# A change to a kernel

A Trainium2 kernel in raw Bass. Each change is traced through the code before it is run; then its result is given, and at the end why.

## The inputs

From the reference program:

~~~python
kernel_name = 'mk_xattn_seq_d1_seqx_r8_1af5b7'
_drawn_inputs = setup_inputs
def setup_inputs(seed: int=0):
    np.random.seed(seed)
    _w = jnp.asarray
    def _rec_inputs():
        import jax
        import jax.numpy as jnp
        _rk = jax.random.key(seed)
        x = -0.0002928 + 1 * jax.random.normal(jax.random.fold_in(_rk, 1), (16, 100, 128), jnp.float32)
        _lenS = 100 - jax.random.randint(jax.random.fold_in(_rk, 7), (16,), 0, max(1, 100 // 4) + 1, jnp.int32)
        _lenS2 = 1444 - jax.random.randint(jax.random.fold_in(_rk, 8), (16,), 0, max(1, 1444 // 4) + 1, jnp.int32)
        _ctx_1024P = jax.random.normal(jax.random.fold_in(_rk, 11), (16, 16, 128), jnp.float32)
        _ctx_1024c = jax.random.dirichlet(jax.random.fold_in(_rk, 511), 0.3 * jnp.ones((16,), jnp.float32), (16, 1444))
        _ctx_1024t = jnp.einsum('bsk,bkd->bsd', _ctx_1024c, _ctx_1024P)
        _ctx_1024t = _ctx_1024t * jax.lax.rsqrt(jnp.mean(jnp.square(_ctx_1024t)) + 1e-12) * 0.953939
        ctx_1024 = -1.39393e-06 + 0.999914 * (_ctx_1024t + 0.3 * jax.random.normal(jax.random.fold_in(_rk, 611), (16, 1444, 128), jnp.float32))
        return (x, ctx_1024)
    x, ctx_1024 = _rec_inputs()
    def _L0_xattn_setup():
        import jax, jax.numpy as jnp
        import numpy as np
        NUM_HEADS = 16
        NEG = jnp.float32(-2 ** 32 + 1)
        key = jax.random.key(seed)
        ks = jax.random.split(key, 6)
        B, S, D = (2, 256, 128)
        init = (2.0 / (D + D)) ** 0.5
        return {'queries': jax.random.normal(ks[0], (B, S, D), jnp.float32), 'keys': jax.random.normal(ks[1], (B, S, D), jnp.float32), 'values': jax.random.normal(ks[2], (B, S, D), jnp.float32), 'Wq': jax.random.normal(ks[3], (D, D), jnp.float32) * init, 'bq': jnp.zeros((D,), jnp.float32), 'Wk': jax.random.normal(ks[4], (D, D), jnp.float32) * init, 'bk': jnp.zeros((D,), jnp.float32), 'Wv': jax.random.normal(ks[5], (D, D), jnp.float32) * init, 'bv': jnp.zeros((D,), jnp.float32)}
    _L0_xattn_all = _L0_xattn_setup()
    _L0_xattn_in = {k: v for k, v in _L0_xattn_all.items() if k in ('Wq', 'bq', 'Wk', 'bk', 'Wv', 'bv')}
    del _L0_xattn_all
    return {'x': x, 'ctx_1024': ctx_1024, 'L0_xattn_Wq': _L0_xattn_in['Wq'], 'L0_xattn_bq': _L0_xattn_in['bq'], 'L0_xattn_Wk': _L0_xattn_in['Wk'], 'L0_xattn_bk': _L0_xattn_in['bk'], 'L0_xattn_Wv': _L0_xattn_in['Wv'], 'L0_xattn_bv': _L0_xattn_in['bv']}
def setup_inputs(seed=0):
    import zlib
    import numpy as np
    out = dict(_drawn_inputs(seed))
    spreads = {'L0_xattn_bq': (0.0, 0.8), 'L0_xattn_bk': (0.0, 2.0), 'L0_xattn_bv': (0.0, 0.1)}
    factors = {}
    for name, (base, spread) in spreads.items():
        noise = np.random.default_rng([zlib.crc32(name.encode()), seed]).standard_normal(out[name].shape)
        drawn = base * np.exp(spread * noise) if base else spread * noise
        out[name] = jnp.asarray(drawn.astype(out[name].dtype))
    for name, factor in factors.items():
        out[name] = (out[name] * factor).astype(out[name].dtype)
    return out
~~~

## The kernel

This version passes the check below. Parts that the changes do not touch are left out, as marked.

~~~python
from contextlib import ExitStack
import concourse.bass as bass
from concourse import mybir
F32 = mybir.dt.float32
F32R = mybir.dt.float32r
I32 = mybir.dt.int32
ALU = mybir.AluOpType
ACT = mybir.ActivationFunctionType
AX = mybir.AxisListType
P = 128
BANK = 512
SLOTS = 4
HEADS = 16
QUAD = 4
PAIR = 2
VCOLS = 32
TILE = 64
SCORE_SLOTS = 3
PROB_SLOTS = 6
LEAD = 3
BOUND_LIMIT = 60.0
DEN_FLOOR = 1e-30
WARM_UPS = 9
NEG = float(2 ** 32)
# ... lines 25 to 36 left out
):
    B, SQ, D = x.shape
    SK = ctxT.shape[2]
    DH = D // HEADS
    SCALE = 1.0 / DH ** 0.5
    KT = -(-SK // P)
    SKP = KT * P
    QUADS = HEADS // QUAD
    PAIRS = HEADS // PAIR
    HALVES = 2
    HALF_PAIRS = PAIRS // HALVES
    HALF_QUADS = QUADS // HALVES
    UNITS = KT * HALVES
    TILES = P // TILE
    TILE_HEADS = QUAD // TILES
    TCOLS = TILE_HEADS * SQ
    QCOLS = QUAD * SQ
    PCOLS = PAIR * SQ
    VW = D + 1
    VGROUP = 3
    VGROUPS = KT // VGROUP
    KCHUNKS = SKP // BANK
    QB = 4
    QGROUPS = B // QB
    assert D == P and DH * QUAD == 32 and VGROUP * VW <= BANK and HALF_PAIRS * VCOLS == P
    assert UNITS % SCORE_SLOTS == 0 and UNITS % PROB_SLOTS == 0 and B % 2 == 0 and B % QB == 0
    assert LEAD == SCORE_SLOTS and UNITS % LEAD == 0
    assert QB * SQ <= BANK and 2 * QB * SQ <= SK and QGROUPS <= QUADS and QCOLS <= BANK and HALVES * PCOLS <= BANK
    EARLY_UNITS = VGROUPS // HALF_QUADS
    CYCLE = LEAD
    CYCLES = UNITS // CYCLE
    Q_BANKS = (0, 5, 6, 7)
    K_BANKS = (1, 2, 3)
    V_BANKS = (0, 1, 2, 3)
    Q_SPREAD_BANK = 4
    K_SPREAD_BANKS = (4, 5, 6, 7)
    assert SLOTS * DH == 32 and TILES in (1, HALF_QUADS) and HALF_QUADS * QCOLS == HALF_PAIRS * PCOLS
    REPLICAS = SLOTS * QUADS
    Q_HIGH, Q_LOW, K_HIGH, K_LOW = range(4)
    ctx = ExitStack()
    with ctx:
        def sb(name, shape, dt=F32):
            return ctx.enter_context(nc.sbuf_tensor(name, shape, dt))
        def sem(name):
            return ctx.enter_context(nc.semaphore(name))
# ... lines 82 to 89 left out
        ident = sb("ident", [P, P])
# ... lines 91 to 105 left out
        keep = sb("keep", [P, KT])
        values = sb("values", [P, 2, KT, PAIRS, VCOLS])
        probs = sb("probs", [P, PROB_SLOTS, HALF_QUADS, QCOLS])
        o_sb = sb("o_sb", [P, HALVES * PCOLS])
        inv_den = sb("inv_den", [SQ, HALVES * PAIR, HALF_PAIRS])
        o_norm = sb("o_norm", [SQ, D])
        x_sb = sb("x_sb", [SQ, B, D])
        q_sum = sb("q_sum", [SQ, B])
        q_mask = sb("q_mask", [SQ, B])
# ... lines 115 to 124 left out
        g_mask = probs[:].rearrange("p a b c -> p (a b c)")[:, 0:SKP]
        g_scores = probs[:].rearrange("p a b c -> p (a b c)")[0:SQ, SKP:2 * SKP]
        g_probsT = values[:, 1].rearrange("p a b c -> p (a b c)")[:, 0:KT * P].rearrange("p (n q) -> p n q", q=P)
        g_query = o_sb[:, 0:SQ]
        g_out = o_norm
        g_stat = sb("g_stat", [SQ, 4])
        xT_sb = values[:, 1].rearrange("p a b c -> p (a b c)")[:, 0:B * SQ]
        q_high = k_parts[:, 1, 0:QGROUPS, 0:QB * SQ]
        q_low = k_parts[:, 1, 0:QGROUPS, QB * SQ:2 * QB * SQ]
        psum = ctx.enter_context(nc.psum_tensor("psum", [P, SCORE_SLOTS * HALF_QUADS + 2, BANK], F32))
        scores_ps = psum[:, 0:SCORE_SLOTS * HALF_QUADS, :].rearrange("p (a b) c -> p a b c", b=HALF_QUADS)
        o_ps = psum[:, SCORE_SLOTS * HALF_QUADS, :]
        work_ps = psum[:, SCORE_SLOTS * HALF_QUADS + 1, :]
        first_xT_loaded = sem("first_xT_loaded")
        xT_loaded = sem("xT_loaded")
        wq_loaded = sem("wq_loaded")
        bq_loaded = sem("bq_loaded")
# ... lines 142 to 147 left out
        pads_zeroed = sem("pads_zeroed")
# ... lines 149 to 161 left out
        first_k_selected = sem("first_k_selected")
        first_k_spread = sem("first_k_spread")
        q_replicated = sem("q_replicated")
        q_masked = sem("q_masked")
        first_projected = sem("first_projected")
        first_evacuated = sem("first_evacuated")
        work_filled = sem("work_filled")
        work_free = sem("work_free")
# ... lines 170 to 181 left out
        o_copied = sem("o_copied")
        den_read = sem("den_read")
        den_inverted = sem("den_inverted")
        o_half_normed = sem("o_half_normed")
        out_ready = sem("out_ready")
        out_stored = sem("out_stored")
        bound_made = sem("bound_made")
# ... lines 189 to 192 left out
        path_chosen = sem("path_chosen")
        g_loaded = sem("g_loaded")
# ... lines 195 to 207 left out
        g_out_made = sem("g_out_made")
        g_stored = sem("g_stored")
        FIRST_WORKS = KCHUNKS + VGROUPS + KCHUNKS
        WORKS = VGROUPS + 1 + KCHUNKS
        def works_before(b):
            if isinstance(b, int) and b == 0:
                return 0
            skipped = KCHUNKS if isinstance(b, int) and b == B - 1 else 0
            return FIRST_WORKS + WORKS * (b - 1) - skipped
        def pairs_loop(eng, first, last, body):
            with nc.Fori(0, (last - first) // 2, engines=[eng.engine], hint_back_edge=True) as i:
                for k in range(2):
                    body(first + k + 2 * i, (first + k) % 2)
        def general_path(eng, body, after=lambda: None):
            eng.wait_ge(path_chosen, 1)
            passed = eng.value_load(bounded[0:1, 0:1], min_val=0, max_val=B)
            with eng.If(passed < B):
                with nc.Fori(0, B, engines=[eng.engine]) as b:
                    body(b)
                after()
        def row(ap, b):
            return ap[b] if isinstance(b, int) else ap[bass.ds(b, 1)].rearrange("a p n -> (a p) n")
        def x_rows(b):
            return x_sb[:, b, :] if isinstance(b, int) else x_sb[:, bass.ds(b, 1), :].rearrange("q a d -> q (a d)")
        block = ctx.enter_context(nc.Block())
        @block.sync
        def _(sp):
            def load_keys(b, parity):
                sp.dma_start(keyT[:, parity, 0:SK], row(ctxT, b)).then_inc(key_loaded[parity], 16)
            def replicate(parity, source, slots):
                for t in range(QUADS):
                    for s in slots:
                        sp.dma_start(k_parts[s:P:SLOTS, parity, t, 0:SK].bitcast(F32),
                                     source[t:P:QUADS, :].bitcast(F32)).then_inc(k_replicated, 16)
            def spread_keys(b, parity):
                sp.wait_ge(k_high_ready, b + 1)
                replicate(parity, k_high, (0, 2))
                sp.wait_ge(k_low_ready, b + 1)
                replicate(parity, k_low, (1, 3))
            def store(b):
                sp.wait_ge(out_ready, b + 1)
                sp.dma_start(row(out, b), x_rows(b)).then_inc(out_stored, 16)
            sp.dma_start(wk_sb[:], Wk).then_inc(wk_loaded, 16)
            for c in range(KCHUNKS):
                end = min((c + 1) * BANK, SK)
# ... lines 253 to 258 left out
            for ready, count, source, slots in ((q_relued, 2 * QGROUPS, q_high, (0, 1)), (q_split, 3, q_low, (2, 3))):
                sp.wait_ge(ready, count)
                for t in range(QUADS):
                    for n in slots:
                        sp.dma_start(
                            query_rep[n:P:SLOTS, t, :].rearrange("p (g n) -> p g n", n=QB * SQ).bitcast(F32),
                            source[t:P:QUADS].bitcast(F32)).then_inc(q_replicated, 16)
            sp.wait_ge(first_evacuated, KCHUNKS + VGROUPS)
            load_keys(2, 0)
            sp.wait_ge(first_q_selected, 1)
            sp.wait_ge(q_replicated, 16 * REPLICAS)
            spread_keys(1, 1)
            sp.wait_ge(work_filled, KCHUNKS + VGROUPS)
            load_keys(3, 1)
            sp.wait_ge(scores_ready, UNITS)
            spread_keys(2, 0)
            def batch(b, parity, load=True, spread=True):
                if load:
                    sp.wait_ge(work_filled, works_before(b) + VGROUPS)
                    load_keys(b + 3, 1 - parity)
                if spread:
                    sp.wait_ge(scores_ready, UNITS * (b + 1))
                    spread_keys(b + 2, parity)
                store(b - 1)
            pairs_loop(sp, 1, B - 3, batch)
            batch(B - 3, (B - 3) % 2, load=False)
            store(B - 3)
            store(B - 2)
            store(B - 1)
            sp.wait_ge(out_stored, 16 * B)
            def general(b):
                sp.dma_start(x_rows(b), row(x, b)).then_inc(g_loaded, 16)
                sp.dma_start(keyT[:, 0, 0:SK], row(ctxT, b)).then_inc(g_loaded, 16)
                sp.wait_ge(g_out_made, b + 1)
                sp.dma_start(row(out, b), g_out[:]).then_inc(g_stored, 16)
            general_path(sp, general, lambda: sp.wait_ge(g_stored, 16 * B))
        @block.gpsimd
        def _(pool):
            selected = selectors[:].bitcast(F32)
            nc.gpsimd.memset(selected, 0.0).then_inc(selecting, 1)
            pool.wait_ge(selecting, 1)
            for kind, copies in ((Q_HIGH, slice(0, 2)), (Q_LOW, slice(2, 4)),
# ... lines 301 to 319 left out
            pool.wait_ge(ident_ready, 2)
            nc.gpsimd.memset(values[:, 0, :, :, PAIR * DH + 1:], 0.0).then_inc(values_zeroed, 1)
            nc.gpsimd.memset(k_parts[:, :, :, SK:SKP].bitcast(F32), 0.0).then_inc(pads_zeroed, 1)
            pool.wait_ge(q_projected, QGROUPS)
            nc.gpsimd.memset(values[:, 1, :, :, PAIR * DH + 1:], 0.0).then_inc(values_zeroed, 1)
        @block.scalar
        def _(act):
# ... lines 327 to 358 left out
            def batch(b, parity):
                for u in range(UNITS):
                    act.wait_ge(scores_ready, UNITS * b + u + 1)
                    if not isinstance(b, int) or b > 0 or u >= PROB_SLOTS:
                        act.wait_ge(pv_done, UNITS * b + u + 1 - PROB_SLOTS)
                    nc.scalar.activation(probs[:, u % PROB_SLOTS], scores_ps[:, u % SCORE_SLOTS, :, 0:QCOLS],
                                         ACT.Exp, scale=SCALE).then_inc(probs_ready, 1)
# ... lines 366 to 368 left out
            def general(b):
                with nc.Fori(0, HEADS, engines=[act.engine]) as h:
                    n = b * HEADS + h
                    act.wait_ge(g_masked, 4 * n + 4)
                    nc.scalar.activation(g_scores[:, 0:SK], g_scores[:, 0:SK], ACT.Exp, bias=g_stat[:, 1:2],
                                         accum_out=g_stat[:, 2:3]).then_inc(g_exped, 1)
            general_path(act, general)
        @block.tensor
        def _(pe):
            def work(index):
                if not isinstance(index, int) or index > 0:
                    pe.wait_ge(work_free, index)
# ... lines 381 to 389 left out
                    mm = nc.tensor.matmul(bank[m:m + VCOLS, n * VW:(n + 1) * VW],
                                          keyT[:, parity, at + m:at + m + VCOLS], wv_sb[:], start=True, stop=True)
                return mm
            def transpose_outputs():
                for n in range(HALVES * PAIR):
                    mm = nc.tensor.transpose(work_ps[0:SQ, n * P:(n + 1) * P], o_sb[:, n * SQ:(n + 1) * SQ],
                                             ident[:])
                return mm
            def prepare(b, parity, k, index):
                if k == 0:
                    pe.wait_ge(key_loaded[parity], 8 * (b - parity) + 16 * parity)
                work(index)
                if k < KCHUNKS:
                    mm = project_keys(work_ps, parity, k)
                else:
                    for n in range(VGROUP):
                        mm = project_values(work_ps, parity, k - KCHUNKS, n)
                mm.then_inc(work_filled, 1)
# ... lines 408 to 428 left out
            def value_products(b, parity, u):
                kt, half = divmod(u, HALVES)
                if u == 0:
                    pe.wait_ge(v_ready, (KT + 1) * (b + 1))
                    if not isinstance(b, int) or b > 0:
                        pe.wait_ge(o_copied, b)
                pe.wait_ge(probs_ready, UNITS * b + u + 1)
                for c in range(HALF_PAIRS):
                    n, tile = divmod(c, TILES)
                    mm = nc.tensor.matmul(
                        o_ps[c * VCOLS:(c + 1) * VCOLS, half * PCOLS:(half + 1) * PCOLS],
                        values[:, parity, kt, half * HALF_PAIRS + c, :],
                        probs[:, u % PROB_SLOTS, tile, n * PCOLS:(n + 1) * PCOLS],
                        start=(u == 0), stop=(kt == KT - 1), skip_group_check=True)
                mm.then_inc(pv_done, 1)
            NEXT, AFTER = 1, 2
            OUTPUTS = (-1, 0)
            KEYS = tuple((c, AFTER) for c in range(KCHUNKS))
            VALUES = tuple((KCHUNKS + g, NEXT) for g in range(VGROUPS))
            SIDE_WORK = tuple((step,) for step in VALUES + KEYS + (OUTPUTS,))
            FIRST_SIDE_WORK = (((0, NEXT), (1, NEXT)), ((2, NEXT),), *((step,) for step in VALUES), KEYS[0:2], KEYS[2:])
            LAST_SIDE_WORK = ((), (OUTPUTS,)) + ((),) * (CYCLES - 2)
            assert CYCLES == len(SIDE_WORK) == len(FIRST_SIDE_WORK) == len(LAST_SIDE_WORK)
            def batch(b, parity, first=False, last=False, keys=True):
                used = works_before(b)
                side = FIRST_SIDE_WORK if first else LAST_SIDE_WORK if last else SIDE_WORK
                def next_scores(u):
                    if u < UNITS:
                        scores(b, parity, u)
                    elif not last:
                        scores(b + 1, 1 - parity, u - UNITS)
                def side_work(step):
                    nonlocal used
                    k, ahead = step
                    if step == OUTPUTS:
                        work(used)
                        pe.wait_ge(o_copied, b)
                        transpose_outputs().then_inc(work_filled, 1)
                        used = used + 1
                    elif keys or ahead == NEXT:
                        prepare(b + ahead, (parity + ahead) % 2, k, used)
                        used = used + 1
                for cycle in range(CYCLES):
                    units = range(cycle * CYCLE, (cycle + 1) * CYCLE)
                    for step in side[cycle][:-1]:
                        side_work(step)
                    for u in units:
                        next_scores(u + LEAD)
                    for step in side[cycle][-1:]:
                        side_work(step)
                    if last and cycle == CYCLES // 2:
                        check_batches(used)
                    if last and cycle == CYCLES // 2 + 1:
                        count_batches()
                    for u in units:
                        value_products(b, parity, u)
                return used
# ... lines 486 to 558 left out
            batch(B - 3, (B - 3) % 2)
            batch(B - 2, (B - 2) % 2, keys=False)
            used = batch(B - 1, 1, last=True)
            pe.wait_ge(path_chosen, 1)
            pe.wait_ge(o_copied, B)
            transpose_outputs().then_inc(work_filled, 1)
            def general(b):
                pe.wait_ge(g_loaded, 32 * (b + 1))
                for c in range(KCHUNKS):
                    nc.tensor.matmul(psum[:, c, :], wk_mixed[:], keyT[:, 0, c * BANK:(c + 1) * BANK],
                                     start=True, stop=True)
                    nc.tensor.matmul(psum[:, KCHUNKS + c, :], ones[:], keyT[:, 0, c * BANK:(c + 1) * BANK],
                                     start=True, stop=True).then_inc(g_projected, 1)
                pe.wait_ge(g_keys_made, 3 * (b + 1))
                for kt in range(KT):
                    c, n = divmod(kt, BANK // P)
                    nc.tensor.matmul(psum[:, c, n * P:(n + 1) * P], keyT[:, 0, kt * P:(kt + 1) * P],
                                     wv_sb[:, 0:D], start=True, stop=True).then_inc(g_values_projected, 1)
                with nc.Fori(0, HEADS, engines=[pe.engine]) as h:
                    n = b * HEADS + h
                    pe.wait_ge(g_prepared, 2 * (b + 1))
                    pe.wait_ge(g_query_made, n + 1)
                    for c in range(KCHUNKS):
                        mm = nc.tensor.matmul(psum[0:SQ, c, :], g_query, g_keys[:, c * BANK:(c + 1) * BANK],
                                              start=True, stop=True)
                    mm.then_inc(g_scored, 1)
                    pe.wait_ge(g_exped, n + 1)
                    for kt in range(KT):
                        c, m = divmod(kt, BANK // P)
                        mm = nc.tensor.transpose(psum[:, KCHUNKS + c, m * P:m * P + SQ],
                                                 g_scores[:, kt * P:(kt + 1) * P], ident[0:SQ, 0:SQ])
                    mm.then_inc(g_transposed, 1)
                    pe.wait_ge(g_copied, n + 1)
                    for kt in range(KT):
                        mm = nc.tensor.matmul(work_ps[0:SQ, 0:DH], g_probsT[:, kt, 0:SQ],
                                              g_values[:, kt, bass.ds(h * DH, DH)],
                                              start=(kt == 0), stop=(kt == KT - 1))
                    mm.then_inc(g_summed, 1)
            general_path(pe, general)
        @block.vector
        def _(dve):
            v = nc.vector
            def read_keys(b, c, index, before=True):
                end = min((c + 1) * BANK, SK)
                filled, free, bank = (work_filled, work_free, work_ps) if before else \
                    (first_projected, first_evacuated, psum[:, K_BANKS[c], :])
                if c == 0 and before:
                    dve.wait_ge(k_high_ready, b)
                    dve.wait_ge(k_cent_ready, b)
                dve.wait_ge(filled, index + 1)
                v.tensor_scalar(k_raw[:, c * BANK:end], bank[:, 0:end - c * BANK], bk_sb[:], None,
                                ALU.add, ALU.max, accum_out=k_chunk_max[:, c:c + 1]).then_inc(free, 1)
# ... lines 611 to 623 left out
            def bound_scores(b, parity):
                at = slice(b, b + 1) if isinstance(b, int) else bass.ds(b, 1)
                v.tensor_tensor(bound_terms[:, at], k_max[:, parity:parity + 1], q_max[:, at], ALU.mult
                                ).then_inc(bound_made, 1)
            def finish_values(b, parity, g, index, before=True):
                rows = slice(g * VGROUP, (g + 1) * VGROUP)
                filled, free, bank = (work_filled, work_free, work_ps) if before else \
                    (first_projected, first_evacuated, psum[:, V_BANKS[g], :])
                dve.wait_ge(filled, index + 1)
                work = bank[:, 0:VGROUP * VW].rearrange("p (n w) -> p n w", w=VW)
                v.tensor_scalar(keep[:, rows], work[:, :, D], 0.0, None, ALU.not_equal).then_inc(keep_ready, 1)
                v.tensor_tensor(v_biased[:, g % 2], work[:, :, 0:D],
                                bv_sb[:].unsqueeze(1).to_broadcast([P, VGROUP, D]), ALU.add
                                ).then_inc(free, 1)
                dve.wait_ge(keep_ready, VGROUPS * b + g + 1)
                dve.wait_ge(free, index + 1)
                for n in range(VGROUP):
                    kt = g * VGROUP + n
                    v.tensor_scalar(values[:, parity, kt, :, 0:PAIR * DH],
                                    v_biased[:, g % 2, n].rearrange("p (a w) -> p a w", w=PAIR * DH),
                                    0.0, keep[:, kt:kt + 1], ALU.max, ALU.mult).then_inc(v_ready, 1)
            def finish_keep(b, parity):
                v.tensor_copy(values[:, parity, :, :, PAIR * DH],
                              keep[:].unsqueeze(2).to_broadcast([P, KT, PAIRS])).then_inc(v_ready, 1)
                at = slice(b, b + 1) if isinstance(b, int) else bass.ds(b, 1)
                v.tensor_reduce(kept_keys[:, at], keep[:], AX.X, ALU.add).then_inc(kept_counted, 1)
            def spread_queries(b, parity):
                src = query_rep[:, :, b * SQ:(b + 1) * SQ] if isinstance(b, int) else \
                    query_rep[:, :, bass.ds(b * SQ, SQ)]
                for t in range(QUADS):
                    ins = v.tensor_tensor(
                        query_bd[:, parity, t, :].rearrange("p (h q) -> p h q", h=TILE_HEADS),
                        src[:, t].bitcast(F32).unsqueeze(1).to_broadcast([P, TILE_HEADS, SQ]),
                        blockmask[:].unsqueeze(2).to_broadcast([P, TILE_HEADS, SQ]), ALU.mult)
                ins.then_inc(qbd_ready, 1)
            def copy_outputs(b):
                dve.wait_ge(pv_done, UNITS * (b + 1))
                v.tensor_copy(o_sb[:], o_ps[:, 0:HALVES * PCOLS]).then_inc(o_copied, 1)
            def finish_outputs(b, index):
                dve.wait_ge(work_filled, index + 1)
                t = work_ps[0:SQ, :].rearrange("q (rj c w) -> q rj c w", c=HALF_PAIRS, w=VCOLS)
                v.tensor_scalar(inv_den[:], t[:, :, :, PAIR * DH], DEN_FLOOR, None, ALU.max).then_inc(den_read, 1)
                dve.wait_ge(den_read, b + 1)
                v.reciprocal(inv_den[:], inv_den[:]).then_inc(den_inverted, 1)
                dve.wait_ge(den_inverted, b + 1)
                o = o_norm[:].rearrange("q (r c j d) -> q r c j d", r=HALVES, c=HALF_PAIRS, j=PAIR)
                t = work_ps[0:SQ, :].rearrange("q (r j c w) -> q r j c w", r=HALVES, j=PAIR, w=VCOLS)
                i = inv_den[:].rearrange("q (r j) c -> q r j c", j=PAIR)
                for j, done in ((0, o_half_normed), (1, work_free)):
                    v.tensor_tensor(o[:, :, :, j, :], t[:, :, j, :, j * DH:(j + 1) * DH],
                                    i[:, :, j, :].unsqueeze(3).to_broadcast([SQ, HALVES, HALF_PAIRS, DH]),
                                    ALU.mult).then_inc(done, 1)
                dve.wait_ge(o_half_normed, b + 1)
                dve.wait_ge(work_free, index + 1)
                at = slice(b, b + 1) if isinstance(b, int) else bass.ds(b, 1)
                v.scalar_tensor_tensor(out=x_rows(b), in0=o_norm[:], scalar=q_mask[:, at], in1=x_rows(b),
                                       op0=ALU.mult, op1=ALU.add).then_inc(out_ready, 1)
            def split_keys(b, parity, used):
                max_keys(b, parity, used)
                if isinstance(b, int) and b == 1:
                    dve.wait_ge(first_k_selected, KCHUNKS * QUADS)
                else:
                    dve.wait_ge(k_replicated, 16 * REPLICAS * (b - 1))
                center_keys(k_high, parity, k_high_ready)
                center_keys(k_cent, parity, k_cent_ready)
            def finish_keys(b):
                dve.wait_ge(k_high_ready, b + 1)
                dve.wait_ge(k_cent_ready, b + 1)
                low_keys(k_low_ready)
            def first_batch():
# ... lines 694 to 700 left out
                dve.wait_ge(mask_step, 1 + QUAD)
                dve.wait_ge(q_replicated, 16 * REPLICAS)
                spread_queries(1, 1)
                for g in range(1, VGROUPS):
                    finish_values(1, 1, g, used + g)
                finish_keep(1, 1)
                max_queries()
                bound_scores(0, 0)
                bound_scores(1, 1)
                mask_queries()
                used = used + VGROUPS
                for c in range(KCHUNKS):
                    read_keys(2, c, used + c)
                split_keys(2, 0, used + KCHUNKS)
            def batch(b, parity, last=False, keys=True):
                used = works_before(b)
                copy_outputs(b - 1)
                if last:
                    finish_outputs(b - 1, used)
                    return used + 1
                finish_keys(b + 1)
                for g in range(VGROUPS):
                    finish_values(b + 1, 1 - parity, g, used + g)
                    if g == 0:
                        spread_queries(b + 1, 1 - parity)
                finish_keep(b + 1, 1 - parity)
                bound_scores(b + 1, 1 - parity)
                used = used + VGROUPS
                if keys:
                    for c in range(KCHUNKS):
                        read_keys(b + 2, c, used + c)
                    used = used + KCHUNKS
                    split_keys(b + 2, parity, used)
                finish_outputs(b - 1, used)
            def mask_queries():
                dve.wait_ge(x_loaded, 16)
                v.tensor_reduce(q_sum[:], x_sb[:], AX.X, ALU.add).then_inc(q_masked, 1)
                dve.wait_ge(q_masked, 2)
                v.tensor_scalar(q_mask[:], q_sum[:], 0.0, None, ALU.not_equal).then_inc(q_masked, 1)
                dve.wait_ge(q_masked, 3)
            def max_queries():
                v.tensor_reduce(q_max[:], queryT[:].rearrange("p (b q) -> p b q", b=B), AX.X, ALU.max
                                ).then_inc(q_masked, 1)
                dve.wait_ge(q_masked, 1)
            def low_queries(groups, at):
                relued = queryT[:].rearrange("p (g n) -> p g n", n=QB * SQ)
                v.tensor_tensor(q_low[:, groups, at], relued[:, groups, at], q_high[:, groups, at].bitcast(F32),
                                ALU.subtract).then_inc(q_split, 1)
            def mix_columns(target, source, done):
                v.tensor_copy(target[:].rearrange("d (i t) -> d i t", t=QUADS),
                              source[:].rearrange("d (t i) -> d i t", t=QUADS)).then_inc(done, 1)
# ... lines 752 to 781 left out
            pairs_loop(dve, 1, B - 3, batch)
            batch(B - 3, (B - 3) % 2)
            batch(B - 2, (B - 2) % 2, keys=False)
            used = batch(B - 1, 1, last=True)
            dve.wait_ge(checks_summed, 1)
            v.tensor_reduce(batch_checks[:, 0:1], work_ps[0:B, 0:HEADS], AX.X, ALU.max).then_inc(check_step, 1)
            v.tensor_scalar(batch_checks[:, 2:3], work_ps[0:B, HEADS:HEADS + 1], 0.5, None, ALU.is_ge
                            ).then_inc(check_step, 1)
# ... lines 790 to 794 left out
                            ).then_inc(check_step, 1)
            dve.wait_ge(checks_summed, 2)
            v.tensor_copy(bounded[:], work_ps[0:1, 0:1]).then_inc(path_chosen, 1)
            copy_outputs(B - 1)
            finish_outputs(B - 1, used)
            def flat(ap, parts=P):
                return ap.rearrange("p (c n) -> p c n", n=BANK)
            def general(b):
                at = bass.ds(b, 1)
                dve.wait_ge(g_projected, KCHUNKS * (b + 1))
                v.tensor_scalar(flat(g_keys[:]), psum[:, 0:KCHUNKS, :], bk_sb[:], 0.0, ALU.add, ALU.max
                                ).then_inc(g_keys_made, 1)
                v.tensor_scalar(flat(g_keep[:]), psum[:, KCHUNKS:2 * KCHUNKS, :], 0.0, None, ALU.not_equal
                                ).then_inc(g_keys_made, 1)
                dve.wait_ge(g_keys_made, 3 * b + 2)
                v.tensor_scalar(g_mask, g_keep[:], -1.0, NEG, ALU.add, ALU.mult).then_inc(g_keys_made, 1)
                dve.wait_ge(g_values_projected, KT * (b + 1))
                for c in range(KCHUNKS):
                    n = BANK // P
                    ins = v.tensor_tensor(g_values[:, c * n:(c + 1) * n, :],
                                          psum[:, c, :].rearrange("p (n w) -> p n w", w=D),
                                          bv_sb[:].unsqueeze(1).to_broadcast([P, n, D]), ALU.add)
                ins.then_inc(g_prepared, 1)
                dve.wait_ge(g_prepared, 2 * b + 1)
                v.tensor_scalar(g_values, g_values, 0.0, None, ALU.max).then_inc(g_prepared, 1)
                with nc.Fori(0, HEADS, engines=[dve.engine]) as h:
                    n = b * HEADS + h
                    dve.wait_ge(g_keys_made, 3 * (b + 1))
                    v.tensor_scalar(g_query, queryT[:, bass.ds(b * SQ, SQ)], head_sum[:, bass.ds(h, 1)], None,
                                    ALU.mult).then_inc(g_query_made, 1)
                    dve.wait_ge(g_scored, n + 1)
                    v.scalar_tensor_tensor(out=flat(g_scores, SQ), in0=psum[0:SQ, 0:KCHUNKS, :], scalar=SCALE,
                                           in1=flat(g_keep[0:SQ, :]), op0=ALU.mult, op1=ALU.mult
                                           ).then_inc(g_masked, 1)
                    dve.wait_ge(g_masked, 4 * n + 1)
                    v.tensor_tensor(g_scores, g_scores, g_mask[0:SQ], ALU.add).then_inc(g_masked, 1)
                    dve.wait_ge(g_masked, 4 * n + 2)
                    v.tensor_reduce(g_stat[:, 0:1], g_scores[:, 0:SK], AX.X, ALU.max).then_inc(g_masked, 1)
                    dve.wait_ge(g_masked, 4 * n + 3)
                    v.memset(g_scores[:, SK:SKP], 0.0)
                    v.tensor_scalar(g_stat[:, 1:2], g_stat[:, 0:1], -1.0, None, ALU.mult).then_inc(g_masked, 1)
                    dve.wait_ge(g_exped, n + 1)
                    v.reciprocal(g_stat[:, 3:4], g_stat[:, 2:3]).then_inc(g_inverted, 1)
                    dve.wait_ge(g_transposed, n + 1)
                    for c in range(KCHUNKS):
                        m = BANK // P
                        ins = v.tensor_copy(g_probsT[:, c * m:(c + 1) * m, 0:SQ],
                                            psum[:, KCHUNKS + c, :].rearrange("p (n q) -> p n q", q=P)[:, :, 0:SQ])
                    ins.then_inc(g_copied, 1)
                    dve.wait_ge(g_summed, n + 1)
                    dve.wait_ge(g_inverted, n + 1)
                    v.tensor_scalar(g_out[:, bass.ds(h * DH, DH)], work_ps[0:SQ, 0:DH], g_stat[:, 3:4], None,
                                    ALU.mult).then_inc(g_head_done, 1)
                dve.wait_ge(g_head_done, HEADS * (b + 1))
                v.scalar_tensor_tensor(out=g_out[:], in0=g_out[:], scalar=q_mask[:, at],
                                       in1=x_rows(b),
                                       op0=ALU.mult, op1=ALU.add).then_inc(g_out_made, 1)
                dve.wait_ge(g_stored, 16 * (b + 1))
            general_path(dve, general)
def kernel(**inputs):
# ... lines 855 to 870 left out
    args = [nc.dram_tensor(f"in_{name}", value.shape, mybir.dt.from_np(value.dtype), kind="ExternalInput").ap()
            for name, value in arrays.items()]
    args.append(nc.dram_tensor("out", a["x"].shape, F32, kind="ExternalOutput").ap())
# ... lines 874 to 877 left out
~~~

## The check

Each version is built for the chip and then run in the instruction-level simulator with its race detector on. The run must end, and the outputs must be finite and agree with the reference within bounds. A version can fail by a data race, a semaphore race, a deadlock, NaN or inf, wrong values, a read of memory that it has not written, or a refusal by the build. The simulator fills memory that was never written with NaN and refuses most reads of bytes that still belong to an earlier tile.

## Change 1, to the kernel above

~~~diff
--- before.py
+++ after.py
@@ -62,6 +62,9 @@
     assert UNITS % SCORE_SLOTS == 0 and UNITS % PROB_SLOTS == 0 and B % 2 == 0 and B % QB == 0
     assert LEAD == SCORE_SLOTS and UNITS % LEAD == 0
     assert QB * SQ <= BANK and 2 * QB * SQ <= SK and QGROUPS <= QUADS and QCOLS <= BANK and HALVES * PCOLS <= BANK
+    SPANS = 4
+    SPAN = SQ // SPANS
+    assert SPANS * SPAN == SQ and SPAN <= 32 and HALVES * PAIR * SPANS * 32 == BANK and VCOLS == 32
     EARLY_UNITS = VGROUPS // HALF_QUADS
     CYCLE = LEAD
     CYCLES = UNITS // CYCLE
@@ -106,9 +109,11 @@
         keep = sb("keep", [P, KT])
         values = sb("values", [P, 2, KT, PAIRS, VCOLS])
         probs = sb("probs", [P, PROB_SLOTS, HALF_QUADS, QCOLS])
-        o_sb = sb("o_sb", [P, HALVES * PCOLS])
-        inv_den = sb("inv_den", [SQ, HALVES * PAIR, HALF_PAIRS])
-        o_norm = sb("o_norm", [SQ, D])
+        turned = sb("turned", [P, HALVES, PAIR, SPANS, VCOLS])
+        inv_den = sb("inv_den", [P, HALVES, PAIR, SPANS])
+        o_norm = sb("o_norm", [P, HALVES, SPANS, PAIR * DH])
+        residual = sb("residual", [P, 2, HALVES, SPANS, PAIR * DH])
+        row_mask = sb("row_mask", [P, SPANS, B])
         x_sb = sb("x_sb", [SQ, B, D])
         q_sum = sb("q_sum", [SQ, B])
         q_mask = sb("q_mask", [SQ, B])
@@ -125,8 +130,8 @@
         g_mask = probs[:].rearrange("p a b c -> p (a b c)")[:, 0:SKP]
         g_scores = probs[:].rearrange("p a b c -> p (a b c)")[0:SQ, SKP:2 * SKP]
         g_probsT = values[:, 1].rearrange("p a b c -> p (a b c)")[:, 0:KT * P].rearrange("p (n q) -> p n q", q=P)
-        g_query = o_sb[:, 0:SQ]
-        g_out = o_norm
+        g_query = turned[:].rearrange("p h j g w -> p (h j g w)")[:, 0:SQ]
+        g_out = o_norm[0:SQ].rearrange("q h g e -> q (h g e)")
         g_stat = sb("g_stat", [SQ, 4])
         xT_sb = values[:, 1].rearrange("p a b c -> p (a b c)")[:, 0:B * SQ]
         q_high = k_parts[:, 1, 0:QGROUPS, 0:QB * SQ]
@@ -135,6 +140,7 @@
         scores_ps = psum[:, 0:SCORE_SLOTS * HALF_QUADS, :].rearrange("p (a b) c -> p a b c", b=HALF_QUADS)
         o_ps = psum[:, SCORE_SLOTS * HALF_QUADS, :]
         work_ps = psum[:, SCORE_SLOTS * HALF_QUADS + 1, :]
+        o_spans = o_ps.rearrange("p (h j g r) -> p h j g r", h=HALVES, j=PAIR, g=SPANS)
         first_xT_loaded = sem("first_xT_loaded")
         xT_loaded = sem("xT_loaded")
         wq_loaded = sem("wq_loaded")
@@ -162,7 +168,11 @@
         first_k_selected = sem("first_k_selected")
         first_k_spread = sem("first_k_spread")
         q_replicated = sem("q_replicated")
+        q_summed = sem("q_summed")
         q_masked = sem("q_masked")
+        q_maxed = sem("q_maxed")
+        rows_masked = sem("rows_masked")
+        residual_loaded = sem("residual_loaded")
         first_projected = sem("first_projected")
         first_evacuated = sem("first_evacuated")
         work_filled = sem("work_filled")
@@ -182,6 +192,7 @@
         o_copied = sem("o_copied")
         den_read = sem("den_read")
         den_inverted = sem("den_inverted")
+        den_masked = sem("den_masked")
         o_half_normed = sem("o_half_normed")
         out_ready = sem("out_ready")
         out_stored = sem("out_stored")
@@ -208,7 +219,7 @@
         g_out_made = sem("g_out_made")
         g_stored = sem("g_stored")
         FIRST_WORKS = KCHUNKS + VGROUPS + KCHUNKS
-        WORKS = VGROUPS + 1 + KCHUNKS
+        WORKS = VGROUPS + KCHUNKS
         def works_before(b):
             if isinstance(b, int) and b == 0:
                 return 0
@@ -244,9 +255,25 @@
                 replicate(parity, k_high, (0, 2))
                 sp.wait_ge(k_low_ready, b + 1)
                 replicate(parity, k_low, (1, 3))
-            def store(b):
+            def by_spans(ap, b, c):
+                return row(ap, b).rearrange("(g r) (h c e) -> c r h g e", r=SPAN, h=HALVES, e=PAIR * DH)[c]
+            def load_residual(b, parity):
+                for c in range(HALF_PAIRS):
+                    at = c * VCOLS
+                    sp.dma_start(residual[at:at + SPAN, parity], by_spans(x, b, c)).then_inc(residual_loaded, 16)
+            def store(b, parity):
                 sp.wait_ge(out_ready, b + 1)
-                sp.dma_start(row(out, b), x_rows(b)).then_inc(out_stored, 16)
+                for c in range(HALF_PAIRS):
+                    at = c * VCOLS
+                    sp.dma_start(by_spans(out, b, c), residual[at:at + SPAN, parity]).then_inc(out_stored, 16)
+            def spread_masks():
+                sp.wait_ge(q_masked, 1)
+                sp.wait_ge(pads_zeroed, 4)
+                for c in range(HALF_PAIRS):
+                    for g in range(SPANS):
+                        at = c * VCOLS
+                        sp.dma_start(row_mask[at:at + SPAN, g, :], q_mask[g * SPAN:(g + 1) * SPAN, :]
+                                     ).then_inc(rows_masked, 16)
             sp.dma_start(wk_sb[:], Wk).then_inc(wk_loaded, 16)
             for c in range(KCHUNKS):
                 end = min((c + 1) * BANK, SK)
@@ -268,29 +295,33 @@
             sp.wait_ge(first_q_selected, 1)
             sp.wait_ge(q_replicated, 16 * REPLICAS)
             spread_keys(1, 1)
+            spread_masks()
+            load_residual(0, 0)
+            load_residual(1, 1)
             sp.wait_ge(work_filled, KCHUNKS + VGROUPS)
             load_keys(3, 1)
             sp.wait_ge(scores_ready, UNITS)
             spread_keys(2, 0)
             def batch(b, parity, load=True, spread=True):
+                store(b - 1, 1 - parity)
                 if load:
                     sp.wait_ge(work_filled, works_before(b) + VGROUPS)
                     load_keys(b + 3, 1 - parity)
+                sp.wait_ge(out_stored, 16 * HALF_PAIRS * b)
+                load_residual(b + 1, 1 - parity)
                 if spread:
                     sp.wait_ge(scores_ready, UNITS * (b + 1))
                     spread_keys(b + 2, parity)
-                store(b - 1)
             pairs_loop(sp, 1, B - 3, batch)
             batch(B - 3, (B - 3) % 2, load=False)
-            store(B - 3)
-            store(B - 2)
-            store(B - 1)
-            sp.wait_ge(out_stored, 16 * B)
+            batch(B - 2, (B - 2) % 2, load=False, spread=False)
+            store(B - 2, B % 2)
+            store(B - 1, 1 - B % 2)
+            sp.wait_ge(out_stored, 16 * HALF_PAIRS * B)
             def general(b):
-                sp.dma_start(x_rows(b), row(x, b)).then_inc(g_loaded, 16)
                 sp.dma_start(keyT[:, 0, 0:SK], row(ctxT, b)).then_inc(g_loaded, 16)
                 sp.wait_ge(g_out_made, b + 1)
-                sp.dma_start(row(out, b), g_out[:]).then_inc(g_stored, 16)
+                sp.dma_start(row(out, b), g_out).then_inc(g_stored, 16)
             general_path(sp, general, lambda: sp.wait_ge(g_stored, 16 * B))
         @block.gpsimd
         def _(pool):
@@ -320,6 +351,8 @@
             pool.wait_ge(ident_ready, 2)
             nc.gpsimd.memset(values[:, 0, :, :, PAIR * DH + 1:], 0.0).then_inc(values_zeroed, 1)
             nc.gpsimd.memset(k_parts[:, :, :, SK:SKP].bitcast(F32), 0.0).then_inc(pads_zeroed, 1)
+            nc.gpsimd.memset(residual[:], 0.0)
+            nc.gpsimd.memset(row_mask[:], 0.0).then_inc(pads_zeroed, 1)
             pool.wait_ge(q_projected, QGROUPS)
             nc.gpsimd.memset(values[:, 1, :, :, PAIR * DH + 1:], 0.0).then_inc(values_zeroed, 1)
         @block.scalar
@@ -390,11 +423,6 @@
                     mm = nc.tensor.matmul(bank[m:m + VCOLS, n * VW:(n + 1) * VW],
                                           keyT[:, parity, at + m:at + m + VCOLS], wv_sb[:], start=True, stop=True)
                 return mm
-            def transpose_outputs():
-                for n in range(HALVES * PAIR):
-                    mm = nc.tensor.transpose(work_ps[0:SQ, n * P:(n + 1) * P], o_sb[:, n * SQ:(n + 1) * SQ],
-                                             ident[:])
-                return mm
             def prepare(b, parity, k, index):
                 if k == 0:
                     pe.wait_ge(key_loaded[parity], 8 * (b - parity) + 16 * parity)
@@ -436,18 +464,18 @@
                 for c in range(HALF_PAIRS):
                     n, tile = divmod(c, TILES)
                     mm = nc.tensor.matmul(
-                        o_ps[c * VCOLS:(c + 1) * VCOLS, half * PCOLS:(half + 1) * PCOLS],
+                        o_spans[c * VCOLS:(c + 1) * VCOLS, half, :, :, 0:SPAN],
                         values[:, parity, kt, half * HALF_PAIRS + c, :],
-                        probs[:, u % PROB_SLOTS, tile, n * PCOLS:(n + 1) * PCOLS],
+                        probs[:, u % PROB_SLOTS, tile, n * PCOLS:(n + 1) * PCOLS].rearrange(
+                            "p (j g r) -> p j g r", j=PAIR, r=SPAN),
                         start=(u == 0), stop=(kt == KT - 1), skip_group_check=True)
                 mm.then_inc(pv_done, 1)
             NEXT, AFTER = 1, 2
-            OUTPUTS = (-1, 0)
             KEYS = tuple((c, AFTER) for c in range(KCHUNKS))
             VALUES = tuple((KCHUNKS + g, NEXT) for g in range(VGROUPS))
-            SIDE_WORK = tuple((step,) for step in VALUES + KEYS + (OUTPUTS,))
+            SIDE_WORK = tuple((step,) for step in VALUES + KEYS) + ((),)
             FIRST_SIDE_WORK = (((0, NEXT), (1, NEXT)), ((2, NEXT),), *((step,) for step in VALUES), KEYS[0:2], KEYS[2:])
-            LAST_SIDE_WORK = ((), (OUTPUTS,)) + ((),) * (CYCLES - 2)
+            LAST_SIDE_WORK = ((),) * CYCLES
             assert CYCLES == len(SIDE_WORK) == len(FIRST_SIDE_WORK) == len(LAST_SIDE_WORK)
             def batch(b, parity, first=False, last=False, keys=True):
                 used = works_before(b)
@@ -460,12 +488,7 @@
                 def side_work(step):
                     nonlocal used
                     k, ahead = step
-                    if step == OUTPUTS:
-                        work(used)
-                        pe.wait_ge(o_copied, b)
-                        transpose_outputs().then_inc(work_filled, 1)
-                        used = used + 1
-                    elif keys or ahead == NEXT:
+                    if keys or ahead == NEXT:
                         prepare(b + ahead, (parity + ahead) % 2, k, used)
                         used = used + 1
                 for cycle in range(CYCLES):
@@ -559,11 +582,8 @@
             batch(B - 3, (B - 3) % 2)
             batch(B - 2, (B - 2) % 2, keys=False)
             used = batch(B - 1, 1, last=True)
-            pe.wait_ge(path_chosen, 1)
-            pe.wait_ge(o_copied, B)
-            transpose_outputs().then_inc(work_filled, 1)
             def general(b):
-                pe.wait_ge(g_loaded, 32 * (b + 1))
+                pe.wait_ge(g_loaded, 16 * (b + 1))
                 for c in range(KCHUNKS):
                     nc.tensor.matmul(psum[:, c, :], wk_mixed[:], keyT[:, 0, c * BANK:(c + 1) * BANK],
                                      start=True, stop=True)
@@ -656,28 +676,29 @@
                         src[:, t].bitcast(F32).unsqueeze(1).to_broadcast([P, TILE_HEADS, SQ]),
                         blockmask[:].unsqueeze(2).to_broadcast([P, TILE_HEADS, SQ]), ALU.mult)
                 ins.then_inc(qbd_ready, 1)
-            def copy_outputs(b):
+            def turn_outputs(b):
                 dve.wait_ge(pv_done, UNITS * (b + 1))
-                v.tensor_copy(o_sb[:], o_ps[:, 0:HALVES * PCOLS]).then_inc(o_copied, 1)
-            def finish_outputs(b, index):
-                dve.wait_ge(work_filled, index + 1)
-                t = work_ps[0:SQ, :].rearrange("q (rj c w) -> q rj c w", c=HALF_PAIRS, w=VCOLS)
-                v.tensor_scalar(inv_den[:], t[:, :, :, PAIR * DH], DEN_FLOOR, None, ALU.max).then_inc(den_read, 1)
+                v.transpose(turned[:].rearrange("p h j g w -> p (h j g w)"), o_ps).then_inc(o_copied, 1)
+            def finish_outputs(b, parity):
+                at = slice(b, b + 1) if isinstance(b, int) else bass.ds(b, 1)
+                dve.wait_ge(o_copied, b + 1)
+                v.tensor_scalar(inv_den[:], turned[:, :, :, :, PAIR * DH], DEN_FLOOR, None, ALU.max).then_inc(den_read, 1)
                 dve.wait_ge(den_read, b + 1)
                 v.reciprocal(inv_den[:], inv_den[:]).then_inc(den_inverted, 1)
+                if isinstance(b, int) and b == 0:
+                    dve.wait_ge(rows_masked, 16 * HALF_PAIRS * SPANS)
                 dve.wait_ge(den_inverted, b + 1)
-                o = o_norm[:].rearrange("q (r c j d) -> q r c j d", r=HALVES, c=HALF_PAIRS, j=PAIR)
-                t = work_ps[0:SQ, :].rearrange("q (r j c w) -> q r j c w", r=HALVES, j=PAIR, w=VCOLS)
-                i = inv_den[:].rearrange("q (r j) c -> q r j c", j=PAIR)
-                for j, done in ((0, o_half_normed), (1, work_free)):
-                    v.tensor_tensor(o[:, :, :, j, :], t[:, :, j, :, j * DH:(j + 1) * DH],
-                                    i[:, :, j, :].unsqueeze(3).to_broadcast([SQ, HALVES, HALF_PAIRS, DH]),
-                                    ALU.mult).then_inc(done, 1)
-                dve.wait_ge(o_half_normed, b + 1)
-                dve.wait_ge(work_free, index + 1)
-                at = slice(b, b + 1) if isinstance(b, int) else bass.ds(b, 1)
-                v.scalar_tensor_tensor(out=x_rows(b), in0=o_norm[:], scalar=q_mask[:, at], in1=x_rows(b),
-                                       op0=ALU.mult, op1=ALU.add).then_inc(out_ready, 1)
+                i = inv_den[:].rearrange("p h j g -> p (h j) g")
+                v.tensor_tensor(i, i, row_mask[:, :, at].rearrange("p g a -> p (g a)").unsqueeze(1).to_broadcast(
+                    [P, HALVES * PAIR, SPANS]), ALU.mult).then_inc(den_masked, 1)
+                dve.wait_ge(den_masked, b + 1)
+                for j in range(PAIR):
+                    v.tensor_tensor(o_norm[:, :, :, j * DH:(j + 1) * DH], turned[:, :, j, :, j * DH:(j + 1) * DH],
+                                    inv_den[:, :, j].unsqueeze(3).to_broadcast([P, HALVES, SPANS, DH]),
+                                    ALU.mult).then_inc(o_half_normed, 1)
+                dve.wait_ge(o_half_normed, PAIR * (b + 1))
+                dve.wait_ge(residual_loaded, 16 * HALF_PAIRS * (b + 1))
+                v.tensor_tensor(residual[:, parity], residual[:, parity], o_norm[:], ALU.add).then_inc(out_ready, 1)
             def split_keys(b, parity, used):
                 max_keys(b, parity, used)
                 if isinstance(b, int) and b == 1:
@@ -701,23 +722,23 @@
                 dve.wait_ge(mask_step, 1 + QUAD)
                 dve.wait_ge(q_replicated, 16 * REPLICAS)
                 spread_queries(1, 1)
+                mask_queries()
                 for g in range(1, VGROUPS):
                     finish_values(1, 1, g, used + g)
                 finish_keep(1, 1)
                 max_queries()
                 bound_scores(0, 0)
                 bound_scores(1, 1)
-                mask_queries()
                 used = used + VGROUPS
                 for c in range(KCHUNKS):
                     read_keys(2, c, used + c)
                 split_keys(2, 0, used + KCHUNKS)
             def batch(b, parity, last=False, keys=True):
                 used = works_before(b)
-                copy_outputs(b - 1)
+                turn_outputs(b - 1)
+                finish_outputs(b - 1, 1 - parity)
                 if last:
-                    finish_outputs(b - 1, used)
-                    return used + 1
+                    return
                 finish_keys(b + 1)
                 for g in range(VGROUPS):
                     finish_values(b + 1, 1 - parity, g, used + g)
@@ -729,19 +750,16 @@
                 if keys:
                     for c in range(KCHUNKS):
                         read_keys(b + 2, c, used + c)
-                    used = used + KCHUNKS
-                    split_keys(b + 2, parity, used)
-                finish_outputs(b - 1, used)
+                    split_keys(b + 2, parity, used + KCHUNKS)
             def mask_queries():
                 dve.wait_ge(x_loaded, 16)
-                v.tensor_reduce(q_sum[:], x_sb[:], AX.X, ALU.add).then_inc(q_masked, 1)
-                dve.wait_ge(q_masked, 2)
+                v.tensor_reduce(q_sum[:], x_sb[:], AX.X, ALU.add).then_inc(q_summed, 1)
+                dve.wait_ge(q_summed, 1)
                 v.tensor_scalar(q_mask[:], q_sum[:], 0.0, None, ALU.not_equal).then_inc(q_masked, 1)
-                dve.wait_ge(q_masked, 3)
             def max_queries():
                 v.tensor_reduce(q_max[:], queryT[:].rearrange("p (b q) -> p b q", b=B), AX.X, ALU.max
-                                ).then_inc(q_masked, 1)
-                dve.wait_ge(q_masked, 1)
+                                ).then_inc(q_maxed, 1)
+                dve.wait_ge(q_maxed, 1)
             def low_queries(groups, at):
                 relued = queryT[:].rearrange("p (g n) -> p g n", n=QB * SQ)
                 v.tensor_tensor(q_low[:, groups, at], relued[:, groups, at], q_high[:, groups, at].bitcast(F32),
@@ -782,7 +800,7 @@
             pairs_loop(dve, 1, B - 3, batch)
             batch(B - 3, (B - 3) % 2)
             batch(B - 2, (B - 2) % 2, keys=False)
-            used = batch(B - 1, 1, last=True)
+            batch(B - 1, 1, last=True)
             dve.wait_ge(checks_summed, 1)
             v.tensor_reduce(batch_checks[:, 0:1], work_ps[0:B, 0:HEADS], AX.X, ALU.max).then_inc(check_step, 1)
             v.tensor_scalar(batch_checks[:, 2:3], work_ps[0:B, HEADS:HEADS + 1], 0.5, None, ALU.is_ge
@@ -795,8 +813,8 @@
                             ).then_inc(check_step, 1)
             dve.wait_ge(checks_summed, 2)
             v.tensor_copy(bounded[:], work_ps[0:1, 0:1]).then_inc(path_chosen, 1)
-            copy_outputs(B - 1)
-            finish_outputs(B - 1, used)
+            turn_outputs(B - 1)
+            finish_outputs(B - 1, 1)
             def flat(ap, parts=P):
                 return ap.rearrange("p (c n) -> p c n", n=BANK)
             def general(b):
@@ -846,7 +864,7 @@
                     v.tensor_scalar(g_out[:, bass.ds(h * DH, DH)], work_ps[0:SQ, 0:DH], g_stat[:, 3:4], None,
                                     ALU.mult).then_inc(g_head_done, 1)
                 dve.wait_ge(g_head_done, HEADS * (b + 1))
-                v.scalar_tensor_tensor(out=g_out[:], in0=g_out[:], scalar=q_mask[:, at],
+                v.scalar_tensor_tensor(out=g_out, in0=g_out, scalar=q_mask[:, at],
                                        in1=x_rows(b),
                                        op0=ALU.mult, op1=ALU.add).then_inc(g_out_made, 1)
                 dve.wait_ge(g_stored, 16 * (b + 1))
~~~

### Trace

1. The diff, hunk by hunk.
   - Adds SPANS=4 and SPAN=25.
   - Replaces `o_sb` by `turned` [128,2,2,4,32], reshapes `inv_den` and `o_norm`, and adds `residual` [128,2,2,4,16] and `row_mask` [128,4,16].
   - Re-aliases `g_query` and `g_out`, and adds the `o_spans` view of bank 6.
   - Adds semaphores `q_summed`, `q_maxed`, `rows_masked`, `residual_loaded`, `den_masked`.
   - WORKS goes from 7 to 6.
   - SP: per-quadrant residual loads and stores, mask spreading, a new batch order, and a smaller general load.
   - Pool: two memsets.
   - PE: output transposes removed, strided PV output, g_loaded count 16.
   - DVE: 32x32 transpose, a new finish, `mask_queries` moved earlier, output work moved to the head of each batch.

2. Shapes. DH=8, QUAD=4, HALF_PAIRS=4, and HALVES*PAIR*SPANS*32 = 512 = BANK, so the assert holds. SBUF growth is 448+1024+256 = 1728 bytes per partition; the whole total cannot be formed from the printed lines.

3. PV matmul. The output `o_spans[c*32:(c+1)*32, half, :, :, 0:SPAN]` is [32,2,4,25], 200 elements within one bank. The moving side has column j*100+g*25+r, also 200. Does `start=(u == 0)` still serve both halves? For u=0 each c clears the bits of its own quadrant of bank 6; u=1 has start False, finds its columns clear and overwrites. The Trainium skill's PSUM page states that rule, zero region included. The groups stay correct.

4. Transpose. `v.transpose(turned..., o_ps)` reads 512 columns, while PV writes only 25 of each 32. Are columns 25..31 of each block ever written? Bank 6 is in `Q_BANKS` and `K_SPREAD_BANKS`, so start-up work goes there; how many columns it covers is in the left-out `project_queries` and `select`. A 512-column key chunk would fill it. What those columns hold is not visible, so no finding rests on them. If finite, row_mask is zero on rows 25..31: `inv_den` becomes 0 there, `o_norm` 0, and those rows are not stored.

5. Value mapping. After the transpose, partition c*32+r, block (h,j,g), word w holds value w of pair h*4+c, query g*25+r. Word 16 is the denominator; head j uses words j*8..j*8+7. `by_spans` splits D as (h c e) = (2,4,16), so column h*64+c*16+e matches head order. Each DRAM side is [25,2,4,16], the SBUF side likewise. Values land correctly. The Trainium skill does not give a dimension limit for these copies.

6. DVE operands. All inputs start at partition 0. Every tensor_tensor in the finish is [128,2,4,8], [128,4,4] or [128,2,4,16] on both sides. The transpose has one PSUM input. RAW steps have waits: o_copied b+1, den_read b+1, den_inverted b+1, den_masked b+1, o_half_normed 2(b+1). Nothing is missing.

7. Work counts. FIRST_WORKS=9, WORKS=6. Batch 1 starts at 9 and batch 2 at 15; batch 14 omits 3 key works, so B-1 starts at 9+84-3=90. PE does 3 values plus 3 keys per batch, and DVE frees six. SIDE_WORK has 6+1 entries beside 8 cycles (UNITS=24, LEAD=3)? KEYS has 3 entries and VALUES has VGROUPS = 12/3 = 4, so the counts need correcting.

8. Correction of step 7: VGROUPS=4. Then FIRST_WORKS = 3+4+3 = 10, WORKS = 7, SIDE_WORK has 4+3+1 = 8 entries and CYCLES = 8. The start for b=15 is 10+98-3 = 105. DVE frees four values and three keys, seven a batch. PE and DVE agree.

9. Bank 6 reuse. PE at u=0 waits `o_copied >= b`, raised by the transpose of batch b-1. For b=1 that is 1, raised by `turn_outputs(0)` at the head of DVE batch 1, which waits only `pv_done >= 24`. No cycle appears.

10. Mask spreading. SP waits `q_masked >= 1`; DVE runs `mask_queries` after waiting `q_replicated`, whose DMAs SP issued earlier. Sixteen DMAs give rows_masked 256, and DVE waits 16*4*4 = 256, the total. That wait is unambiguous. SP also waits `pads_zeroed >= 4`; the increments besides the two printed ones are in left-out lines. The memset of `residual` precedes the signalled memset of `row_mask` on Pool with the same per-core partitions, so it is done by then.

11. Stores. In SP batch b, `store(b - 1, 1 - parity)` brings the issued total to 64b and the next wait is `out_stored >= 64*b`, the full issued count. Reloading `residual[:, 1-parity]` follows that wait, so the slot is not overwritten while stored. This closes.

12. Loads. SP issues `load_residual(0, 0)` and `load_residual(1, 1)` back to back, with no wait between: eight DMAs, each `.then_inc(residual_loaded, 16)`, total 128. DVE in `finish_outputs(0, 0)` waits `residual_loaded >= 16 * HALF_PAIRS * (b + 1)` = 64 and then reads `residual[:, 0]`. Can increments of batch 1's loads meet 64? Nothing makes SP wait for 64 before issuing the second set. The Trainium skill's DMA page says that completion is not FIFO per issuing engine and that two in-flight DMAs sharing one semaphore can satisfy a threshold before the first has landed. With slowest dimension 25, k is 5, so the sequencer posts 11 at once per DMA: eight of them give 88, above 64, with no data landed.

13. Is the first case closed by elapsed work? The path from SP's loads to DVE's read has only PE and ACT progress for batch 0 behind `pv_done >= 24`; none waits on residual_loaded. So only time separates them, not order.

14. Middle trip, b=2 in SP: `out_ready >= 2` proves DVE passed residual_loaded >= 128, then load 3 is issued. Nothing has made SP wait for load 2 (issued in batch 1) on `residual_loaded`. DVE's next wait, for batch 2, is 192, with 256 issued. The same ambiguity recurs each trip. Last: batch 14 issues load 15 (total 1024) and the wait for batch 14 is 960, ambiguous again; only the final 1024 is exact.

15. The surrounding code avoids this: `key_loaded[parity]` is split by parity, and `k_replicated` is waited at its full count before `k_high_ready` allows the next spread. The new semaphore has neither guard.

16. General path. `g_loaded` falls to 16 per batch with one DMA, matching; x_rows stays untouched since stores come from `residual`. `g_query` and `g_out` alias buffers only DVE last wrote. PE waits path_chosen in `general_path`. This closes.

17. Weighing. The value mapping, PSUM groups and counts hold. The residual_loaded wait can be met by increments of a different batch's loads, from the first batch on and independent of left-out lines. The data read it guards would be unordered too, but the first thing at fault is the wait itself. Stale pad columns are a lesser, unseen possibility. The forecast is a semaphore race.

Verdict before the run: it fails with a semaphore race (chance of passing: 14 in 100).

### Result

The version failed with a data race.

~~~text
RaceCondition: Single-core race (core 0)
READ(row_mask) without proper synchronization with prior op WRITE(row_mask) that updates rows_masked to 16, but this READ only waited on rows_masked >= 0. The prior op is SDMA packets on HWDGE queue of SP (qSPDynamicHW) engines 0,1,2,3,4 (#41 on engine 0).
Prior Instruction I-102 :  SP DMACopy wait:S[pads_zeroed]>=4 out=[dt.float32@row_mask_set:[[64, 25], [1, 16]]] in=[dt.float32@q_mask_set:[[16, 25], [1, 16]]] queue=qSPDynamicHW mode=Copy oob_is_err=True cce_op=AluOpType.bypass single_packet=False ant_dge_precooked=False  update:S[rows_masked]+=16
Current Instruction I-3398 : DVE TensorTensor out=[dt.float32@inv_den_set:[[16, 128], [1, 16]]] in=[dt.float32@inv_den_set:[[16, 128], [1, 16]], dt.float32@row_mask_set:R[DVE_tmp_3401][[64, 128], [0, 4], [16, 4]]] op=AluOpType.mult  update:S[den_masked]++1
~~~

## Trying a fix

The message says that the DVE product I-3398 reads `row_mask` having waited for 0 on `rows_masked`, while SP's I-102 writes that tensor. In `finish_outputs` the wait for 16 * 4 * 4 = 256 is emitted only if `isinstance(b, int) and b == 0`. The change calls it for batch 0 from the first trip of `pairs_loop`, where `b - 1` is a loop expression; its integer calls start at 12. The wait is never emitted, which step 10 missed. A repair must wait for 256 before the product. Doing so at every call keeps the load hidden behind batch 0 and also orders DVE's `q_mask` write through SP. Separately, steps 12 and 14 rightly found that `residual_loaded` mixes two batches' loads, so it is split by parity.

~~~diff
--- before.py
+++ after.py
@@ -173,5 +173,5 @@
         q_maxed = sem("q_maxed")
         rows_masked = sem("rows_masked")
-        residual_loaded = sem("residual_loaded")
+        residual_loaded = [sem(f"residual_loaded_{n}") for n in range(2)]
         first_projected = sem("first_projected")
         first_evacuated = sem("first_evacuated")
@@ -261,5 +261,5 @@
                 for c in range(HALF_PAIRS):
                     at = c * VCOLS
-                    sp.dma_start(residual[at:at + SPAN, parity], by_spans(x, b, c)).then_inc(residual_loaded, 16)
+                    sp.dma_start(residual[at:at + SPAN, parity], by_spans(x, b, c)).then_inc(residual_loaded[parity], 16)
             def store(b, parity):
                 sp.wait_ge(out_ready, b + 1)
@@ -686,6 +686,5 @@
                 dve.wait_ge(den_read, b + 1)
                 v.reciprocal(inv_den[:], inv_den[:]).then_inc(den_inverted, 1)
-                if isinstance(b, int) and b == 0:
-                    dve.wait_ge(rows_masked, 16 * HALF_PAIRS * SPANS)
+                dve.wait_ge(rows_masked, 16 * HALF_PAIRS * SPANS)
                 dve.wait_ge(den_inverted, b + 1)
                 i = inv_den[:].rearrange("p h j g -> p (h j) g")
@@ -698,5 +697,5 @@
                                     ALU.mult).then_inc(o_half_normed, 1)
                 dve.wait_ge(o_half_normed, PAIR * (b + 1))
-                dve.wait_ge(residual_loaded, 16 * HALF_PAIRS * (b + 1))
+                dve.wait_ge(residual_loaded[parity], 8 * HALF_PAIRS * (b - parity) + 16 * HALF_PAIRS)
                 v.tensor_tensor(residual[:, parity], residual[:, parity], o_norm[:], ALU.add).then_inc(out_ready, 1)
             def split_keys(b, parity, used):
~~~

All sixteen mask copies are issued before SP needs anything from DVE's batch 1, so waiting for 256 adds no cycle. Each residual semaphore gains 64 per load: batches 0 and 1 wait for 64, batches 2 and 3 for 128. A parity's next load follows `out_ready`, hence the earlier wait. One more semaphore is used. The unsignalled `residual` memset and the columns of bank 6 that PV does not write remain the main risks, and a pass is more likely than not. Chance of passing: 77 in 100.

The patched version passed the check.

The message and the pass together bear out the missing wait on `rows_masked` as the fault, and the added wait cures it. The wait runs in every `finish_outputs` though only the first needs it. A single wait before `pairs_loop` would also give the order. The parity split was never run alone, so no run shows that the check needs it. The change is kept whole, and the patched version was not run on a chip.

## Why change 1 failed

The deciding rule is partly the code's build-time `if`, which emits nothing when it is false, and partly the Trainium skill's DMA page: only a full completion count shows that data has landed. Before the change `finish_outputs` read `q_mask`, which DVE made itself and waited for with `dve.wait_ge(q_masked, 3)` in straight-line code; no DMA stood between. A chip has the same missing order. A read before landing could use a zero or partial mask and so drop attention output. How often timing allows that is not run.

The trace in hindsight. Step 10 went wrong. It said "DVE waits 16*4*4 = 256, the total. That wait is unambiguous." It assumed that the printed `wait_ge` is emitted, without tracing which `b` reaches it. Step 6's "Nothing is missing" checked the waits between DVE instructions and missed the one on `row_mask`.

Step 17 ranked `residual_loaded` first, but `row_mask` is read earlier in the same `finish_outputs`.

Step 1 also miscounted: with `VGROUPS` = 4 and `KCHUNKS` = 3, `WORKS` goes from 8 to 7, not from 7 to 6. Step 7 carried the same error, and step 8 corrected its counts.

The second fault, in steps 12 to 14, stands on the code and the DMA page. The message's engines 0 to 4 agree with k = 5 for copies of 25 rows. No run shows the checker objecting to this fault, since the only failing run stopped earlier. The patched version does not have it: it uses `residual_loaded[parity]` with a per-parity count, and each parity's next load is issued after the wait that counted the last one.

To carry over. When a one-time wait is placed behind a Python test such as `isinstance(b, int) and b == 0`, list every caller and check that one really passes that integer; if the first trip runs inside a `Fori` where `b` is a loop expression, the wait is never built.
